# A change to a kernel

A Trainium2 kernel in raw Bass. Each change is traced through the code before it is run; then its result is given, and at the end why.

## The inputs

From the reference program:

~~~python
kernel_name = 'mk_xattn_ffn_d4_seqx_r8_c1eb67'
~~~

The reference program's inputs, by name, type and shape:

~~~text
x: float32 [4, 256, 256]
ctx_2048: float32 [4, 1601, 256]
pos_BxS2: int32 [4, 1601]
itok_BxS_4096_4607: int32 [4, 256]
L0_xattn_W_qkv: float32 [768, 256]
L0_xattn_W_o: float32 [256, 256]
L0_xattn_beta_q: float32 []
L0_xattn_beta_k: float32 []
L0_xattn_gate: float32 []
L0_xattn_log_tau: float32 []
L0_ffn_W1: float32 [8, 256, 512]
L0_ffn_b1: float32 [8, 512]
L0_ffn_W2: float32 [8, 512, 512]
L0_ffn_b2: float32 [8, 512]
L0_ffn_W3: float32 [8, 512, 256]
L0_ffn_b3: float32 [8, 256]
L0_ffn_Wg: float32 [256, 8]
L0_ffn_bg: float32 [8]
L1_xattn_Wq: float32 [2048, 256]
L1_xattn_Wk: float32 [512, 256]
L1_xattn_Wv: float32 [512, 256]
L1_xattn_Wo: float32 [256, 2048]
L1_xattn_q_norm_w: float32 [128]
L1_xattn_k_norm_w: float32 [128]
L1_ffn_weight: float32 [256, 256]
L1_ffn_scale_weight: float32 [256]
L1_ffn_bias: float32 [256]
L2_xattn_q_w: float32 [256, 256]
L2_xattn_q_b: float32 [256]
L2_xattn_k_w: float32 [256, 256]
L2_xattn_k_b: float32 [256]
L2_xattn_v_w: float32 [256, 256]
L2_xattn_v_b: float32 [256]
L2_xattn_k_img_w: float32 [256, 256]
L2_xattn_k_img_b: float32 [256]
L2_xattn_v_img_w: float32 [256, 256]
L2_xattn_v_img_b: float32 [256]
L2_xattn_o_w: float32 [256, 256]
L2_xattn_o_b: float32 [256]
L2_xattn_norm_q_w: float32 [256]
L2_xattn_norm_k_w: float32 [256]
L2_xattn_norm_k_img_w: float32 [256]
L2_ffn_Wg: float32 [256, 8]
L2_ffn_W1: float32 [8, 256, 352]
L2_ffn_W3: float32 [8, 256, 352]
L2_ffn_W2: float32 [8, 352, 256]
L2_ffn_sw1: float32 [256, 352]
L2_ffn_sw3: float32 [256, 352]
L2_ffn_sw2: float32 [352, 256]
L3_xattn_Wq: float32 [256, 2048]
L3_xattn_Wk: float32 [256, 512]
L3_xattn_Wv: float32 [256, 512]
L3_xattn_Wo: float32 [2048, 256]
L3_xattn_q_norm_w: float32 [128]
L3_xattn_k_norm_w: float32 [128]
L3_ffn_w_gate: float32 [256, 8]
L3_ffn_w_gate_up: float32 [8, 256, 256]
L3_ffn_w_down: float32 [8, 128, 256]
L3_ffn_w_sh_gate_up: float32 [256, 1024]
L3_ffn_w_sh_down: float32 [512, 256]
~~~

## The kernel

This version passes the check below. Parts that the changes do not touch are left out, as marked.

~~~python
from contextlib import ExitStack
import concourse.bass as bass
import numpy as np
from concourse import mybir
from concourse.alu_op_type import AluOpType as ALU
F32 = mybir.dt.float32
F32R = mybir.dt.float32r
I32 = mybir.dt.int32
U32 = mybir.dt.uint32
ACT = mybir.ActivationFunctionType
AX = mybir.AxisListType
P = 128
B, S, D = 4, 256, 256
CTX = 1601
CTXP = CTX + 1
DC = D // P
QT = S // P
TT = B * QT
CTILES = -(-CTX // P)
CLAST = CTX - (CTILES - 1) * P
TOPK_CTX = 54
HALVES = ((0, 0), (0, 1), (1, 0))
def flat2(a):
    return a.rearrange("p a b -> p (a b)")
class Step:
    def __init__(self, eng, sem):
        self.eng, self.sem, self.n = eng, sem, 0
    def __call__(self, ins):
        self.n += 1
        ins.then_inc(self.sem, 1)
        self.eng.wait_ge(self.sem, self.n)
class Stage:
# ... lines 33 to 39 left out
    def sb(self, name, shape, dt=F32):
        return self.ctx.enter_context(self.nc.sbuf_tensor(f"{self.name}_{name}", shape, dt))
    def sem(self, name):
        s = self.ctx.enter_context(self.nc.semaphore(f"{self.name}_{name}"))
        self.sems.append(s)
        return s
    def clear(self):
        nums = sorted(s.num for s in self.sems)
        starts = [n for n in nums if n - 1 not in nums]
        for a in starts:
            e = next(n for n in range(a, a + len(nums) + 1) if n not in nums)
            self.nc.sync.sem_clear(range(a, e))
        self.nc.all_engine_barrier()
# ... lines 53 to 55 left out
        with nc.Block(name="constants") as block:
            @block.sync
            def _(sp):
                load_first(sp)
# ... lines 60 to 69 left out
            def _(act):
                load_weights(act)
                act.wait_ge(made, 4)
                act.activation(m.ident_r[:, :], m.ident[:, :], ACT.Copy).then_inc(made, 1)
                act.activation(m.ones_r[:, :], m.onesf[:, :], ACT.Copy).then_inc(made, 1)
# ... lines 75 to 79 left out
def norm_block(nc, st, m, x_sb, zt_hi, zt_lo, tiles, x_src, sems, scratch, extra_loads=(), name="norm"):
    loaded, extra, dstep, var_ok, rstd_ok, turned, hi_done, lo_done = sems
    stats, mv, rstd, z = scratch
# ... lines 83 to 85 left out
    with nc.Block(name=name) as block:
        @block.sync
        def _(sp):
            if x_src is not None:
                sp.dma_start(x_sb[:, :, :], x_src).then_inc(loaded, 16)
            for dst, src in extra_loads:
                sp.dma_start(dst, src).then_inc(extra, 16)
            if extra_loads:
                sp.wait_ge(extra, 16 * len(extra_loads))
# ... lines 95 to 120 left out
        def _(pool):
            pool.wait_ge(var_ok, 1)
            pool.tensor_tensor(rstd[:, 1, :], rstd[:, 0, :], m.nhalf[:, 0:1].to_broadcast([P, tiles]),
                               ALU.pow).then_inc(rstd_ok, 1)
        @block.tensor
        def _(pe):
            for i, (c, t) in enumerate(slots):
                pe.wait_ge(dstep, 2 * tiles + t + 1)
                ins = pe.transpose(m.ps[:, i // per, (i % per) * P:(i % per + 1) * P],
                                   z[:, t, c * P:(c + 1) * P], m.ident[:, :])
                if i % per == per - 1:
                    ins.then_inc(turned, 1)
        @block.scalar
        def _(act):
            for k in range(n_banks):
                act.wait_ge(turned, k + 1)
                act.activation(zt_hi[:, :, :].rearrange("p c n -> p (c n)")[:, k * 512:(k + 1) * 512],
                               m.ps[:, k, :], ACT.Copy).then_inc(hi_done, 1)
def split_weights(nc, st, name, parts, arrived, w_hi, w_lo, more_loads=None, pool_work=None):
    with nc.Block(name=name) as block:
        @block.sync
        def _(sp):
            for (full, _halves, src), got in zip(parts, arrived):
                sp.dma_start(full, src).then_inc(got, 16)
            if more_loads is not None:
                more_loads(sp)
        if pool_work is not None:
            @block.gpsimd
            def _(pool):
                pool_work(pool)
        @block.scalar
        def _(act):
            for (full, halves, _src), got in zip(parts, arrived):
                act.wait_ge(got, 16)
                act.activation(halves[0], full, ACT.Copy).then_inc(w_hi, 1)
        @block.vector
        def _(dve):
            for i, (full, halves, _src) in enumerate(parts):
                dve.wait_ge(w_hi, i + 1)
                dve.tensor_tensor(halves[1], full, halves[0].bitcast(F32), ALU.subtract).then_inc(w_lo, 1)
    st.clear()
def memory_attention(nc, m, w):
# ... lines 163 to 173 left out
    with Stage(nc, "a0") as st:
        zt = [st.sb(f"zt{i}", [P, DC, S], F32R) for i in range(2)]
        ct = [st.sb(f"ct{i}", [P, DC, CTXP], F32R) for i in range(2)]
        stats, mv, rstd, z = (st.sb("stats", [P, QT, 6]), st.sb("mv", [P, QT, 2]), st.sb("rstd", [P, 2, QT]),
                              st.sb("z", [P, QT, D]))
        rows = [st.sb(f"rows{i}", [P, CTILES, D]) for i in range(3)]
        wf = st.sb("wf", [P, 2, DC * D])
        wr = [st.sb(f"wr{i}", [P, 2, DC * D], F32R) for i in range(2)]
# ... lines 182 to 195 left out
        w_scaled, w_hi, w_lo, kact, dstep, zeroed, coef_ok, var_ok, rstd_ok, z_ok = [
            st.sem(n) for n in "w_scaled w_hi w_lo kact dstep zeroed coef_ok var_ok rstd_ok z_ok".split()]
        item_ready, item_hi, item_rest, item_free, s_ready, raw_ok, neg_ok, exp_ok, mask_ok = [
            st.sem(n) for n in "item_ready item_hi item_rest item_free s_ready raw_ok neg_ok exp_ok mask_ok".split()]
        minus_ok, pt_turned, pt_ok, o_ready, o_hi, o_lo, y_ready, y_done = [
            st.sem(n) for n in "minus_ok pt_turned pt_ok o_ready o_hi o_lo y_ready y_done".split()]
        GATE, TAU, BQ, BK = range(4)
# ... lines 203 to 232 left out
        with nc.Block(name="a0_all") as block:
# ... lines 234 to 378 left out
                def high(b, task):
                    i = number(b, task)
                    (hi, _lo), width = parts(task)
                    act.wait_ge(item_ready, i + 1)
                    if task == ("CX", 0) and b:
                        act.wait_ge(ct_out, 32 * b)
                    act.activation(hi, bank(i)[:, 0:width], ACT.Copy).then_inc(item_hi, 1)
                def low(b, task):
                    i = number(b, task)
                    (_hi, lo), width = parts(task)
                    act.wait_ge(item_rest, i - NI + 1)
                    act.activation(lo, bank(i)[:, 0:width], ACT.Copy).then_inc(item_free, 1)
# ... lines 391 to 450 left out
            def _(pool):
                for i in range(2):
                    pool.memset(ct[i][:, :, CTX:CTXP].bitcast(F32), 0.0).then_inc(zeroed, 1)
                for b in range(B):
                    pool.wait_ge(var_ok, b + 1)
                    pool.tensor_tensor(rstd[:, 1, :], rstd[:, 0, :], m.nhalf[:, 0:1].to_broadcast([P, QT]),
                                       ALU.pow).then_inc(rstd_ok, 1)
# ... lines 458 to 468 left out
                def normalise(b):
                    dve.wait_ge(rstd_ok, b + 1)
                    if b:
                        dve.wait_ge(item_ready, number(b - 1, ("NX", 0)) + 1)
                    for q in range(QT):
                        dve.tensor_scalar(z[:, q, :], m.x[:, QT * b + q, :], mv[:, q, 0:1], rstd[:, 1, q:q + 1],
                                          ALU.subtract, ALU.mult).then_inc(z_ok, 1)
# ... lines 476 to 550 left out
HD = 128
KVH, REP = 4, 4
# ... lines 553 to 603 left out
def grouped_attention(nc, m, name, w, rope):
# ... lines 605 to 614 left out
    T = KT * NG
# ... lines 616 to 619 left out
    half = HD // 2
# ... lines 621 to 623 left out
        zt = [st.sb(f"zt{i}", [P, DC, S], F32R) for i in range(2)]
        ct = [st.sb(f"ct{i}", [P, DC, CTXP], F32R) for i in range(2)]
        stats = st.sb("stats", [P, QT, 6])
        mv = st.sb("mv", [P, QT, 2])
        rstd = st.sb("rstd", [P, 2, QT])
# ... lines 629 to 631 left out
        wf = [st.sb(f"wf{k}", [P, n]) for k, n in enumerate((DC * 2 * HD, DC * REP * HD, REP * D))]
        wr = [[st.sb(f"wr{k}{i}", [P, n], F32R) for i in range(2)]
              for k, n in enumerate((DC * 2 * HD, DC * REP * HD, REP * D))]
# ... lines 635 to 669 left out
        with nc.Block(name=f"{name}_once") as block:
# ... lines 671 to 1055 left out
                    def low(task, dst, hi, width):
                        src = begin(task)
                        dve.tensor_tensor(dst, src[:, 0:width], hi.bitcast(F32), ALU.subtract)\
                           .then_inc(item_free, 1)
# ... lines 1060 to 1080 left out
                    def products(rows, n, cos, sin):
                        bc = by_cos[:, 0:n * HD].rearrange("p (n i d) -> p n i d", n=n, i=2)
                        bs = by_sin[:, 0:n * HD].rearrange("p (n i d) -> p n i d", n=n, i=2)
                        dve.tensor_tensor(bs, rows, sin, ALU.mult)
                        step(dve.tensor_tensor(bc, rows, cos, ALU.mult))
# ... lines 1086 to 1215 left out
        with nc.Block(name=f"{name}_last") as block:
            @block.sync
            def _(sp):
                sp.wait_ge(x_done, QT)
                sp.dma_start(m.x[:, (B - 1) * QT:B * QT, :], x_b[:, :, :]).then_inc(stored, 16)
                sp.wait_ge(stored, 16)
# ... lines 1222 to 1239 left out
            def _(act):
                for k in range(2):
                    act.wait_ge(item_ready, k + 1)
                    act.activation(ot[0][:, k * 512:(k + 1) * 512], m.ps[:, 2 + k, :], ACT.Copy).then_inc(item_act, 1)
# ... lines 1244 to 1253 left out
NE = 8
TOK = B * S
HALF = 512
# ... lines 1257 to 1263 left out
        self.zt = [st.sb(f"zt{i}", [P, DC, TOK], F32R) for i in range(2)]
        self.scratch = (st.sb("stats", [P, TT, 6]), st.sb("mv", [P, TT, 2]), st.sb("rstd", [P, 2, TT]), self.z)
        self.nsem = [st.sem("n_" + n) for n in NORM_SEMS]
    def norm(self, nc, st, m, extra=()):
        norm_block(nc, st, m, self.x, self.zt[0], self.zt[1], TT, None, self.nsem, self.scratch, extra,
                   name=f"{st.name}_norm")
        st.clear()
class Gates:
    def __init__(self, st):
        self.wg_f = st.sb("wg_f", [P, DC, NE])
        self.wg = [st.sb(f"wg{i}", [P, DC, NE], F32R) for i in range(2)]
        self.bias = st.sb("gate_bias", [P, NE])
        self.logit = st.sb("logit", [P, TT, NE])
        self.prob = st.sb("prob", [P, TT, NE])
        self.row = st.sb("gate_row", [P, 2, TT])
        self.top = st.sb("top", [P, TT, 8])
        self.index = st.sb("index", [P, TT, 8], U32)
        self.index_f = st.sb("index_f", [P, TT, 8])
        self.iota_i = st.sb("iota_i", [P, NE], I32)
        self.iota = st.sb("iota", [P, NE])
        self.hot = st.sb("hot", [P, 2, TT, NE])
        self.sems = [st.sem("g_" + n) for n in ("split", "logits", "step", "shifted", "exped", "iota")]
    def route(self, nc, st, m, zt, comb, bias, topk, renorm):
        split, logits, dstep, shifted, exped, iota_ok = self.sems
        with nc.Block(name=f"{st.name}_route") as block:
            @block.scalar
            def _(act):
                act.activation(self.wg[0][:, :, :], self.wg_f[:, :, :], ACT.Copy).then_inc(split, 1)
                act.wait_ge(shifted, 1)
                act.activation(self.prob[:, :, :], self.logit[:, :, :], ACT.Exp).then_inc(exped, 1)
            @block.gpsimd
            def _(pool):
                pool.iota(self.iota_i[:, :], pattern=[[1, NE]], base=0, channel_multiplier=0).then_inc(iota_ok, 1)
# ... lines 1297 to 1310 left out
                def each(a):
                    return a.unsqueeze(2).to_broadcast([P, TT, NE])
# ... lines 1313 to 1354 left out
def gelu_experts(nc, m, w):
    H = 512
    HC = H // P
    NB, BS = SLOT_BLOCKS, SLOT_BLOCK
    BQ = BS // P
# ... lines 1360 to 1362 left out
    WN = cuts[4] + U
    with Stage(nc, "f0") as st:
        f = FfnBase(st, m)
        gates = Gates(st)
        comb = st.sb("comb", [P, TT, NE])
# ... lines 1368 to 1373 left out
        hot = st.sb("hot_both", [P, 2, TT, NE])
# ... lines 1375 to 1378 left out
        after = st.sb("after", [P, NB, NE])
        of_f, of = st.sb("of_f", [P, 2, NB]), st.sb("of", [P, NB], U32)
        wf = st.sb("wf", [P, 3, WN])
        wr = [st.sb(f"wr{i}", [P, cuts[4]], F32R) for i in range(2)]
        zb = st.sb("zb", [P, 2, BQ, D])
        zt = [st.sb(f"zt_b{i}", [P, DC, BS], F32R) for i in range(2)]
        full = st.sb("full", [P, 3, BS])
# ... lines 1386 to 1388 left out
        made, dstep, const_ok, hot_ok, counted, ranked, of_ok, slot_ok = [
            st.sem(n) for n in "made dstep const_ok hot_ok counted ranked of_ok slot_ok".split()]
        turned, copied, b3_ready, b3_done = [st.sem(n) for n in "turned copied b3_ready b3_done".split()]
        w_in, sent, fetched = m.w_in, m.sent, m.fetched
        z_in = [st.sem(f"z_in{i}") for i in range(2)]
        y_out = [st.sem(f"y_out{i}") for i in range(2)]
        w_hi, w_hi2, w_lo, t_ready, zt_hi, zt_lo, h_ready, hi_done, lo_done, full_done, y_ready, y_done, added = [
            st.sem(n) for n in ("w_hi w_hi2 w_lo t_ready zt_hi zt_lo h_ready hi_done lo_done full_done y_ready y_done "
                                "added").split()]
        with nc.Block(name="f0_fill") as block:
            @block.gpsimd
            def _(pool):
                pool.memset(got[:, 0, :], 0.0).then_inc(made, 1)
            @block.sync
            def _(sp):
                sp.wait_ge(made, 1)
                sp.dma_start(m.z_slots.rearrange("(p r) d -> p r d", p=P),
                             got[:, 0:1, :].to_broadcast([P, SLOTS // P, D])).then_inc(m.filled, 16)
# ... lines 1407 to 1412 left out
        with nc.Block(name="f0_experts") as block:
# ... lines 1414 to 1691 left out
def scaled_linear(nc, m, w):
    with Stage(nc, "f1") as st:
        f = FfnBase(st, m)
        wf = st.sb("wf", [P, DC, D])
        wr = [st.sb(f"wr{i}", [P, DC, D], F32R) for i in range(2)]
        scale = st.sb("scale", [P, D])
        bias = st.sb("bias", [P, D])
        w_full, w_hi, w_lo, y_ready, y_done, dstep = [
# ... lines 1700 to 1702 left out
        with nc.Block(name="f1_linear") as block:
# ... lines 1704 to 1717 left out
            def _(act):
                act.wait_ge(w_full, 1)
                act.activation(wr[0][:, :, :], wf[:, :, :], ACT.Copy).then_inc(w_hi, 1)
# ... lines 1721 to 1732 left out
class GatedUnits:
    def __init__(self, st, per):
        self.per = per
        self.wf = st.sb("u_wf", [P, 3, (DC * 2 + 2) * P])
        self.wr = [st.sb(f"u_wr{i}", [P, 3, (DC * 2 + 2) * P], F32R) for i in range(2)]
        self.act = st.sb("u_act", [P, 2, HALF])
        self.full = st.sb("u_full", [P, 2, HALF])
# ... lines 1740 to 1743 left out
    def first_loads(self, w):
        return [(self.wf[:, u, :], w[u, :, :]) for u in range(2)]
    def block(self, nc, m, f, src, weight, name, sizes, ahead):
        (in0, in1, in2, w_hi, w_lo, weight_ok, gu_ready, silu_done, full_done, hi_done, lo_done, y_ready,
         y_done) = self.sems
        per, GU, HT = self.per, DC * 2 * P, TT // 2
        arrived = (in0, in1, in2)
# ... lines 1751 to 1753 left out
        with nc.Block(name=name) as block:
            @block.sync
            def _(sp):
                for u in loads:
                    if u >= 3:
                        sp.wait_ge(w_lo, u - 2)
                    sp.dma_start(self.wf[:, u % 3, :], src(u)).then_inc(arrived[u % 3], 16)
                for u in loads[-2:] if ahead else []:
                    sp.wait_ge(arrived[u % 3], load_count(u))
            @block.scalar
            def _(act):
                def split(u):
                    if u >= 2:
                        act.wait_ge(arrived[u % 3], load_count(u))
                    if u >= 3:
                        act.wait_ge(y_ready, TT * (u - 2))
                    act.activation(self.wr[0][:, u % 3, :], self.wf[:, u % 3, :], ACT.Copy).then_inc(w_hi, 1)
                def hidden(u, hf):
                    i, r = 2 * u + hf, sizes[u]
                    act.wait_ge(gu_ready, i + 1)
                    if i >= 2:
                        act.wait_ge(full_done, i - 1)
                    act.activation(self.act[0:r, i % 2, :], m.ps[0:r, 2 * (i % 3), :], ACT.Silu).then_inc(silu_done, 1)
                    act.wait_ge(full_done, i + 1)
                    if u >= 2:
                        act.wait_ge(y_ready, TT * (u - 1))
                    act.activation(self.h[0][0:r, u % 2, hf * HALF:(hf + 1) * HALF], self.full[0:r, i % 2, :],
                                   ACT.Copy).then_inc(hi_done, 1)
# ... lines 1782 to 1788 left out
            def _(dve):
                if weight is not None:
                    dve.tensor_copy(self.weight[:, :, :], weight).then_inc(weight_ok, 1)
                def split(u):
                    dve.wait_ge(w_hi, u + 1)
                    dve.tensor_tensor(self.wr[1][:, u % 3, :], self.wf[:, u % 3, :],
                                      self.wr[0][:, u % 3, :].bitcast(F32), ALU.subtract).then_inc(w_lo, 1)
                def hidden(u, hf):
                    i, r = 2 * u + hf, sizes[u]
                    dve.wait_ge(silu_done, i + 1)
# ... lines 1799 to 1801 left out
                    dve.tensor_tensor(self.full[0:r, i % 2, :], self.act[0:r, i % 2, :],
                                      m.ps[0:r, 2 * (i % 3) + 1, :], ALU.mult).then_inc(full_done, 1)
                    dve.wait_ge(hi_done, i + 1)
                    cols = slice(hf * HALF, (hf + 1) * HALF)
                    dve.tensor_tensor(self.h[1][0:r, u % 2, cols], self.full[0:r, i % 2, :],
                                      self.h[0][0:r, u % 2, cols].bitcast(F32), ALU.subtract).then_inc(lo_done, 1)
                def outputs(u, hf):
                    for t in range(hf * HT, (hf + 1) * HT):
                        dve.wait_ge(y_ready, u * TT + t + 1)
                        y = m.ps[:, 6 + t % 2, 0:D]
                        if u and not t:
                            dve.wait_ge(y_done, u * TT)
# ... lines 1814 to 1819 left out
                        ins.then_inc(y_done, 1)
# ... lines 1821 to 1823 left out
                for u in range(per):
                    if u:
                        outputs(u - 1, 0)
# ... lines 1827 to 1829 left out
                    if u:
                        outputs(u - 1, 1)
                    hidden(u, 1)
                for hf in range(2):
                    outputs(per - 1, hf)
            @block.tensor
            def _(pe):
                def gate_up(u, hf):
                    i, r = 2 * u + hf, sizes[u]
                    pe.wait_ge(w_hi, u + 1)
                    pe.wait_ge(w_lo, u + 1)
                    if i >= 3:
                        pe.wait_ge(full_done, i - 2)
                    for part in range(2):
                        n = 0
                        for c in range(DC):
                            at = c * 2 * P + part * P
                            for s, v in ((0, 0), (1, 0), (0, 1)):
                                ins = pe.matmul(m.ps[0:r, 2 * (i % 3) + part, :], self.wr[v][:, u % 3, at:at + r],
                                                f.zt[s][:, c, hf * HALF:(hf + 1) * HALF],
                                                start=(n == 0), stop=(n == 3 * DC - 1))
                                n += 1
                    ins.then_inc(gu_ready, 1)
                def down(u, hf):
                    r = sizes[u]
                    pe.wait_ge(lo_done, 2 * u + hf + 1)
                    for t in range(hf * HT, (hf + 1) * HT):
                        if u * TT + t >= 2:
                            pe.wait_ge(y_done, u * TT + t - 1)
                        for n, (s, v) in enumerate(((0, 0), (0, 1), (1, 0))):
                            ins = pe.matmul(m.ps[:, 6 + t % 2, 0:D], self.h[s][0:r, u % 2, t * P:(t + 1) * P],
                                            self.wr[v][0:r, u % 3, GU:GU + D], start=(n == 0), stop=(n == 2))
                        ins.then_inc(y_ready, 1)
                for u in range(per):
                    for hf in range(2):
                        gate_up(u, hf)
                        if u:
# ... lines 1867 to 1894 stand in the diff
    SIZES = [min(P, H - a) for a in range(0, H, P)]
    HC = len(SIZES)
    DROPPED = 4.0 * TOK
    EPB = 4
    with Stage(nc, "f2") as st:
        f = FfnBase(st, m)
        gates = Gates(st)
        units = GatedUnits(st, HC)
# ... lines 1903 to 1912 left out
        hot = st.sb("hot_slots", [P, 2, NE * C], F32R)
        wf = st.sb("wf", [P, EPB, 2 * DC * H + HC * D])
# ... lines 1915 to 1920 left out
        flat_b = st.sb("flat_b", [P, TOK])
        taken = hot
        made, rstep, ranked, flat_ok, hot_ok, disp, xd_ok, fb_ready, fb_ok = [
            st.sem(n) for n in "made rstep ranked flat_ok hot_ok disp xd_ok fb_ready fb_ok".split()]
        xe_ok, g_ready, silu_ok, hid_ok, oe_ready, oe_hi, oe_lo, oe_kept, split_z, low_z, ones_ok = [
            st.sem(n) for n in ("xe_ok g_ready silu_ok hid_ok oe_ready oe_hi oe_lo oe_kept split_z "
                                "low_z ones_ok").split()]
        dt_ok, dt_used, y_done = [st.sem(n) for n in "dt_ok dt_used y_done".split()]
        f.norm(nc, st, m, [(flat2(gates.wg_f[:, :, :]), w["wg"])] + units.first_loads(w["units"])
               + [(wf[:, i, :], w["experts"][i, :, :]) for i in range(EPB - 1)])
        gates.route(nc, st, m, f.zt, None, False, 1, False)
        first = gates.hot[:, 0, :, :]
        with nc.Block(name="f2_dispatch") as block:
            @block.gpsimd
            def _(pool):
                pool.memset(upper[:, :], 1.0).then_inc(made, 1)
                pool.wait_ge(made, 1)
                pool.affine_select(out=upper[:, :], in_=upper[:, :], compare_op=ALU.is_ge, fill=0.0, base=0,
                                   pattern=[[1, P]], channel_multiplier=-1).then_inc(made, 1)
                pool.iota(slot_i[:, :], pattern=[[1, NE * C]], base=0, channel_multiplier=0).then_inc(made, 1)
                pool.iota(row_i[:, :], pattern=[[C, NE]], base=0, channel_multiplier=1).then_inc(made, 1)
            @block.tensor
            def _(pe):
                pe.wait_ge(ones_ok, 2)
# ... lines 1945 to 1965 left out
            def _(dve):
                step = Step(dve, rstep)
                dve.tensor_copy(first_r[:, :, :], first).then_inc(ones_ok, 1)
                dve.wait_ge(made, 4)
                dve.tensor_copy(upper_r[:, :], upper[:, :]).then_inc(ones_ok, 1)
# ... lines 1971 to 1992 left out
            def _(act):
                act.activation(z_r[0][:, :, :], f.z[:, :, :], ACT.Copy).then_inc(split_z, 1)
                act.wait_ge(disp, TT)
                for c in range(DC):
                    act.activation(xd[:, c, :], flat2(m.ps[:, 1 + 2 * c:3 + 2 * c, :]), ACT.Copy).then_inc(xd_ok, 1)
        st.clear()
        units.block(nc, m, f, lambda u: w["units"][u, :, :], None, "f2_shared", SIZES,
                    ahead=False)
        st.clear()
        BLOCKS = NE // EPB
        arrived = [st.sem(f"w_in{u}") for u in range(EPB)]
        with nc.Fori(0, BLOCKS) as e:
            with nc.Block(name="f2_experts") as block:
                @block.sync
                def _(sp):
                    def load(u, of):
                        sp.dma_start(wf[:, u, :], w["experts"][bass.ds(of * EPB + u, 1), :, :]
                                     .rearrange("a p n -> p (a n)")).then_inc(arrived[u], 16)
                    load(EPB - 1, e)
                    for u in range(EPB - 1):
                        sp.wait_ge(oe_ready, u + 1)
                        load(u, (e + 1) % BLOCKS)
                    for u in range(EPB - 1):
                        sp.wait_ge(arrived[u], 16)
                @block.tensor
                def _(pe):
                    def gate_up(u):
# ... lines 2020 to 2025 left out
                        for part in range(2):
                            for o, r in enumerate(SIZES):
                                for c in range(DC):
                                    at = (part * DC + c) * H + o * P
# ... lines 2030 to 2033 left out
                    def down(u):
                        if u >= 2:
                            pe.wait_ge(oe_lo, u - 1)
                        for o, r in enumerate(SIZES):
                            pe.wait_ge(hid_ok, HC * u + o + 1)
                            at = 2 * DC * H + o * D
# ... lines 2040 to 2089 left out
        with nc.Block(name="f2_combine") as block:
# ... lines 2091 to 2111 left out
def image_text_attention(nc, m, w):
# ... lines 2113 to 2127 left out
    with Stage(nc, "a2") as st:
        zt = [st.sb(f"zt{i}", [P, DC, S], F32R) for i in range(2)]
# ... lines 2130 to 2132 left out
        scratch = (st.sb("stats", [P, QT, 6]), st.sb("mv", [P, QT, 2]), st.sb("rstd", [P, 2, QT]), z)
        stats, mv, rstd, _z = scratch
        wide = [DC * 2 * D, DC * 2 * D, DC * D, DC * D]
        wr = [[st.sb(f"wr{k}{i}", [P, n], F32R) for i in range(2)] for k, n in enumerate(wide)]
# ... lines 2137 to 2157 left out
        w_in = [st.sem(f"w_in{i}") for i in range(4)]
        w_hi, w_lo, small_in, zeroed, dstep, pstep = [st.sem(n) for n in "w_hi w_lo small_in zeroed dstep pstep".split()]
        (kv_ready, kb_done, sq_done, rstd_ok, kn_done, hi_done, lo_done, turned, ev_a, ev_b) = [
            st.sem(n) for n in "kv_ready kb_done sq_done rstd_ok kn_done hi_done lo_done turned ev_a ev_b".split()]
# ... lines 2162 to 2191 left out
        wf = k_rows[:, :, :].rearrange("p t d -> p (t d)")
        at = [sum(wide[:k]) for k in range(5)]
        names = ("wkv_img", "wkv_txt", "wq", "wo")
        for lot in ((0, 1), (2, 3)):
            base = at[lot[0]]
# ... lines 2197 to 2207 left out
        with nc.Fori(0, B) as b:
            with nc.Block(name="a2_keys") as block:
# ... lines 2210 to 2325 left out
                def _(dve):
# ... lines 2327 to 2346 left out
                    def low(t):
# ... lines 2348 to 2402 left out
            with nc.Block(name="a2_attend") as block:
                @block.sync
                def _(sp):
                    nxt = (b + 1) % B
                    sp.dma_start(x_n[:, :, :], batch_tokens(m, nxt)).then_inc(x_in, 16)
                    for half, src in zip(ct, (m.ctx_hi, m.ctx_lo)):
                        sp.dma_start(flat2(half[:, :, :]).bitcast(F32), src[bass.ds(nxt, 1), :, :]
                                     .rearrange("a p n -> p (a n)")).then_inc(ct_in, 16)
                    sp.wait_ge(ct_in, 32)
                @block.gpsimd
                def _(pool):
                    pool.wait_ge(var_ok, 1)
                    pool.tensor_tensor(rstd[:, 1, :], rstd[:, 0, :], m.nhalf[:, 0:1].to_broadcast([P, QT]),
                                       ALU.pow).then_inc(nrstd_ok, 1)
# ... lines 2417 to 2512 left out
                def _(act):
# ... lines 2514 to 2521 left out
                    for n in range(TURNS):
# ... lines 2523 to 2525 left out
                        first = 4 + 2 * (n % 2)
# ... lines 2527 to 2537 left out
                def _(dve):
# ... lines 2539 to 2566 left out
                    def row_stats():
# ... lines 2568 to 2575 left out
                    def normalise():
                        dve.wait_ge(nrstd_ok, 1)
                        for q in range(QT):
                            dve.tensor_scalar(z[:, q, :], x_n[:, q, :], mv[:, q, 0:1], rstd[:, 1, q:q + 1],
                                              ALU.subtract, ALU.mult).then_inc(z_ok, 1)
# ... lines 2581 to 2607 left out
                    for q in range(QT):
                        dve.wait_ge(y_ready, q + 1)
                        dve.tensor_tensor(token_tile(m, b, q), token_tile(m, b, q), m.ps[:, 4 + q, 0:D], ALU.add)\
                           .then_inc(y_done, 1)
# ... lines 2612 to 2628 left out
def lay_units(gate, up, down):
    gate, up, down = (np.asarray(a) for a in (gate, up, down))
    n = -(-gate.shape[1] // P)
    out = np.zeros((n, P, 3 * 2 * P), np.float32)
    for u in range(n):
# ... lines 2634 to 2637 left out
        out[u, 0:e - a, 4 * P:] = down[a:e]
    return out
def lay_ffn(i):
# ... lines 2641 to 2650 left out
    down = np.zeros((NE, 3 * P, D), np.float32)
    down[:, 0:w2.shape[1]] = w2
    out["f2_experts"] = np.concatenate([by_partition(i["L2_ffn_W1"]), by_partition(i["L2_ffn_W3"]),
                                        by_partition(down)], axis=2)
# ... lines 2655 to 2657 left out
    I = sgu.shape[1] // 2
    out["f3_units"] = np.concatenate([lay_units(gu[e, :, 0:P], gu[e, :, P:], dn[e]) for e in range(NE)]
                                     + [lay_units(sgu[:, 0:I], sgu[:, I:], sdn)])
    return out
def lay_memory(i):
    wqkv = np.asarray(i["L0_xattn_W_qkv"])
    out = {"a0_wq": by_partition(wqkv[0:D].T), "a0_wo": by_partition(np.asarray(i["L0_xattn_W_o"]).T)}
    for n in ("gate", "log_tau", "beta_q", "beta_k"):
# ... lines 2666 to 2676 left out
def lay_out(i):
    out = {"x": i["x"], "ctx": i["ctx_2048"], "pos": i["pos_BxS2"], "tok": i["itok_BxS_4096_4607"],
           "inv_freq": (1.0 / 10000.0 ** (np.arange(0, HD, 2, dtype=np.float64) / HD)).astype(np.float32)}
    out |= lay_memory(i) | lay_image_text(i) | lay_ffn(i)
    out |= lay_gqa(i["L1_xattn_Wq"].T, i["L1_xattn_Wk"].T, i["L1_xattn_Wv"].T, i["L1_xattn_Wo"].T,
                   i["L1_xattn_q_norm_w"], i["L1_xattn_k_norm_w"], "a1")
# ... lines 2683 to 2689 stand in the diff
    gelu_experts(nc, m, of("f0_"))
    grouped_attention(nc, m, "a1", of("a1_") | {k: d[k] for k in ("pos", "tok", "inv_freq")}, True)
    scaled_linear(nc, m, of("f1_"))
# ... lines 2693 to 2699 stand in the diff
    with ExitStack() as ctx:
        m.ident = ctx.enter_context(nc.sbuf_tensor("ident", [P, P], F32))
        m.ident_r = ctx.enter_context(nc.sbuf_tensor("ident_r", [P, P], F32R))
        m.ones_r = ctx.enter_context(nc.sbuf_tensor("ones_r", [P, P], F32R))
        m.onesf = ctx.enter_context(nc.sbuf_tensor("onesf", [P, P], F32))
        m.nhalf = ctx.enter_context(nc.sbuf_tensor("nhalf", [P, 1], F32))
        m.ps = ctx.enter_context(nc.psum_tensor("ps", [P, 8, 512], F32))
        m.x_slots = ctx.enter_context(nc.sbuf_tensor("x_slots", [P, QT + TT, D], F32))
        m.x = m.x_slots[:, QT:QT + TT, :]
        m.ctx_hi = nc.dram_tensor("ctx_hi", (B, P, DC * CTXP), F32, kind="Internal").ap()
        m.ctx_lo = nc.dram_tensor("ctx_lo", (B, P, DC * CTXP), F32, kind="Internal").ap()
        m.z_slots = nc.dram_tensor("z_slots", (SLOTS, D), F32, kind="Internal").ap()
        m.y_slots = nc.dram_tensor("y_slots", (SLOTS, D), F32, kind="Internal").ap()
# ... lines 2713 to 2726 stand in the diff
    nc = bacc.Bacc("TRN2", target_bir_lowering=False, num_devices=1)
    arrays = {n: np.ascontiguousarray(a) for n, a in lay_out(inputs).items()}
    dram = {n: nc.dram_tensor(f"in_{n}", a.shape, mybir.dt.from_np(a.dtype), kind="ExternalInput").ap()
            for n, a in arrays.items()}
    out = nc.dram_tensor("out_0", (B, S, D), F32, kind="ExternalOutput").ap()
    build(nc, dram, out)
    r = run_bass_kernel_spmd(nc, [{f"in_{n}": a for n, a in arrays.items()}], core_ids=[0])
    return r.results[0]["out_0"]
~~~

## The check

Each version is built for the chip and then run in the instruction-level simulator with its race detector on. The run must end, and the outputs must be finite and agree with the reference within bounds. A version can fail by a data race, a semaphore race, a deadlock, NaN or inf, wrong values, a read of memory that it has not written, or a refusal by the build. The simulator fills memory that was never written with NaN and refuses most reads of bytes that still belong to an earlier tile.

## Change 1, to the kernel above

~~~diff
--- before.py
+++ after.py
@@ -1867,28 +1867,267 @@
                             down(u - 1, hf)
                 for hf in range(2):
                     down(per - 1, hf)
-def silu_experts(nc, m, w):
-    SHARED, PER = 4, 6
-    BLOCKS = (NE + SHARED) // PER
+def silu_experts(nc, m, w, out):
+    SHARED = 4
+    ORDER = [NE + k for k in range(SHARED)] + list(range(NE))
+    N = len(ORDER)
+    GU, UW, HT = DC * 2 * P, (DC * 2 + 2) * P, TT // 2
     with Stage(nc, "f3") as st:
-        f = FfnBase(st, m)
+        z = st.sb("z", [P, TT, D])
+        zt = [st.sb(f"zt{i}", [P, DC, TOK], F32R) for i in range(2)]
+        stats, mv, rstd = st.sb("stats", [P, TT, 6]), st.sb("mv", [P, TT, 2]), st.sb("rstd", [P, 2, TT])
         gates = Gates(st)
-        comb = st.sb("comb", [P, TT, NE + SHARED])
-        units = GatedUnits(st, PER)
-        ones_ok = st.sem("ones_ok")
-        f.norm(nc, st, m, [(flat2(gates.wg_f[:, :, :]), w["wg"])] + units.first_loads(w["units"]))
-        with nc.Block(name="f3_ones") as block:
+        comb = st.sb("comb", [P, TT, NE])
+        wf = st.sb("wf", [P, 3, UW])
+        wr = [st.sb(f"wr{i}", [P, 3, UW], F32R) for i in range(2)]
+        gate = st.sb("gate", [P, 2, HALF])
+        full = st.sb("full", [P, 2, HALF])
+        h = [st.sb(f"h{i}", [P, 2, TOK], F32R) for i in range(2)]
+        arrived = [st.sem(f"w_in{i}") for i in range(3)]
+        wg_in, dstep, var_ok, rstd_ok, z_ok, turned, zt_hi, zt_lo, wg_split, iota_ok = [
+            st.sem(n) for n in "wg_in dstep var_ok rstd_ok z_ok turned zt_hi zt_lo wg_split iota_ok".split()]
+        logits, taken, shifted, exped, w_hi, w_lo, gu_ready, silu_done, full_done, h_hi, h_lo, y_ready, y_done, moved = [
+            st.sem(n) for n in ("logits taken shifted exped w_hi w_lo gu_ready silu_done full_done h_hi h_lo y_ready "
+                                "y_done moved").split()]
+        def half(hf):
+            return slice(hf * HALF, (hf + 1) * HALF)
+        def products(i):
+            return m.ps[:, 2 * (i % 2), :], m.ps[:, 2 * (i % 2) + 1, :]
+        def y_bank(t):
+            return m.ps[:, 4 + t // 2, (t % 2) * D:(t % 2 + 1) * D]
+        def outputs_before(u, t):
+            return TT * (u - SHARED) + (t | 1) + 1
+        with nc.Block(name="f3_all") as block:
+            @block.sync
+            def _(sp):
+                def load(u):
+                    if u >= 3:
+                        sp.wait_ge(w_lo, u - 2)
+                    sp.dma_start(wf[:, u % 3, :], w["units"][ORDER[u], :, :]).then_inc(arrived[u % 3], 16)
+                load(0)
+                sp.dma_start(flat2(gates.wg_f[:, :, :]), w["wg"]).then_inc(wg_in, 16)
+                for u in range(1, N):
+                    load(u)
+                tiles_out = out.rearrange("b (t p) d -> p (b t) d", p=P)
+                for t in range(0, TT, 2):
+                    sp.wait_ge(y_done, TT * NE + t + 2)
+                    sp.dma_start(tiles_out[:, t:t + 2, :], m.x[:, t:t + 2, :]).then_inc(moved, 16)
+                sp.wait_ge(moved, 16 * (TT // 2))
+            @block.tensor
+            def _(pe):
+                def turn(hf):
+                    for c in range(DC):
+                        for t in range(HT):
+                            pe.wait_ge(z_ok, hf * HT + t + 1)
+                            ins = pe.transpose(m.ps[:, 2 * hf + c, t * P:(t + 1) * P],
+                                               z[:, hf * HT + t, c * P:(c + 1) * P], m.ident[:, :])
+                        ins.then_inc(turned, 1)
+                def gate_up(u, hf):
+                    i = 2 * u + hf
+                    pe.wait_ge(w_lo, u + 1)
+                    if u == 0:
+                        pe.wait_ge(zt_lo, DC * (hf + 1))
+                    if i >= 2:
+                        pe.wait_ge(full_done, i - 1)
+                    for part, bank in enumerate(products(i)):
+                        n = 0
+                        for c in range(DC):
+                            at = c * 2 * P + part * P
+                            for s, v in ((0, 0), (1, 0), (0, 1)):
+                                ins = pe.matmul(bank, wr[v][:, u % 3, at:at + P], zt[s][:, c, half(hf)],
+                                                start=(n == 0), stop=(n == 3 * DC - 1))
+                                n += 1
+                    ins.then_inc(gu_ready, 1)
+                def gate_logits():
+                    pe.wait_ge(wg_split, 2)
+                    for t in range(TT):
+                        n = 0
+                        for c in range(DC):
+                            for s, v in HALVES:
+                                ins = pe.matmul(m.ps[:, 7, t * NE:(t + 1) * NE], zt[s][:, c, t * P:(t + 1) * P],
+                                                gates.wg[v][:, c, :], start=(n == 0), stop=(n == 3 * DC - 1))
+                                n += 1
+                    ins.then_inc(logits, 1)
+                def down(u, hf):
+                    pe.wait_ge(h_lo, 2 * u + hf + 1)
+                    if u == 0 and hf:
+                        pe.wait_ge(taken, 1)
+                    for t in range(hf * HT, (hf + 1) * HT):
+                        if u >= SHARED:
+                            pe.wait_ge(y_done, outputs_before(u, t))
+                        for n, (s, v) in enumerate(HALVES):
+                            first = (t % 2 == 0 if u == 0 else u >= SHARED) and n == 0
+                            last = u >= SHARED - 1 and n == 2
+                            ins = pe.matmul(y_bank(t), h[s][:, u % 2, t * P:(t + 1) * P], wr[v][:, u % 3, GU:GU + D],
+                                            start=first, stop=last, skip_group_check=True)
+                        if u >= SHARED - 1:
+                            ins.then_inc(y_ready, 1)
+                turn(0)
+                turn(1)
+                for u in range(N):
+                    for hf in range(2):
+                        gate_up(u, hf)
+                        if u:
+                            down(u - 1, hf)
+                    if u == 0:
+                        gate_logits()
+                for hf in range(2):
+                    down(N - 1, hf)
+            @block.scalar
+            def _(act):
+                def rows_high(k):
+                    hf, c = divmod(k, DC)
+                    act.wait_ge(turned, k + 1)
+                    act.activation(zt[0][:, c, half(hf)], m.ps[:, k, :], ACT.Copy).then_inc(zt_hi, 1)
+                def split(u):
+                    act.wait_ge(arrived[u % 3], 16 * (u // 3 + 1))
+                    if u >= 3:
+                        act.wait_ge(gu_ready, 2 * u - 1)
+                    act.activation(wr[0][:, u % 3, :], wf[:, u % 3, :], ACT.Copy).then_inc(w_hi, 1)
+                def silu(i):
+                    act.wait_ge(gu_ready, i + 1)
+                    if i >= 2:
+                        act.wait_ge(full_done, i - 1)
+                    act.activation(gate[:, i % 2, :], products(i)[0], ACT.Silu).then_inc(silu_done, 1)
+                def high(i):
+                    u, hf = divmod(i, 2)
+                    act.wait_ge(full_done, i + 1)
+                    if u >= 2:
+                        act.wait_ge(gu_ready, i + 1)
+                    act.activation(h[0][:, u % 2, half(hf)], full[:, i % 2, :], ACT.Copy).then_inc(h_hi, 1)
+                split(0)
+                act.wait_ge(wg_in, 16)
+                act.activation(gates.wg[0][:, :, :], gates.wg_f[:, :, :], ACT.Copy).then_inc(wg_split, 1)
+                for k in range(2 * DC):
+                    rows_high(k)
+                for i in range(2 * N):
+                    silu(i)
+                    if i:
+                        high(i - 1)
+                    if i % 2 == 0 and i // 2 + 1 < N:
+                        split(i // 2 + 1)
+                    if i == 1:
+                        act.wait_ge(shifted, 1)
+                        act.activation(gates.prob[:, :, :], gates.logit[:, :, :], ACT.Exp).then_inc(exped, 1)
+                high(2 * N - 1)
             @block.gpsimd
             def _(pool):
-                pool.memset(comb[:, :, NE:], 1.0).then_inc(ones_ok, 1)
-        gates.route(nc, st, m, f.zt, comb, False, 2, True)
-        with nc.Fori(0, BLOCKS) as e:
-            def weights_of(u):
-                first = e * PER if u < PER else ((e + 1) % BLOCKS) * PER
-                return w["units"][bass.ds(first + u % PER, 1), :, :].rearrange("a p n -> p (a n)")
-            units.block(nc, m, f, weights_of, comb[:, :, bass.ds(e * PER, PER)].rearrange("p t e -> p e t"),
-                        "f3_units", [P] * PER, ahead=True)
-            st.clear()
+                def split(u):
+                    pool.wait_ge(w_hi, u + 1)
+                    pool.tensor_tensor(wr[1][:, u % 3, :], wf[:, u % 3, :], wr[0][:, u % 3, :].bitcast(F32),
+                                       ALU.subtract).then_inc(w_lo, 1)
+                def low(i):
+                    u, hf = divmod(i, 2)
+                    pool.wait_ge(h_hi, i + 1)
+                    pool.tensor_tensor(h[1][:, u % 2, half(hf)], full[:, i % 2, :],
+                                       h[0][:, u % 2, half(hf)].bitcast(F32), ALU.subtract).then_inc(h_lo, 1)
+                pool.iota(gates.iota_i[:, :], pattern=[[1, NE]], base=0, channel_multiplier=0).then_inc(iota_ok, 1)
+                for hf in range(2):
+                    pool.wait_ge(var_ok, hf + 1)
+                    rows = slice(hf * HT, (hf + 1) * HT)
+                    pool.tensor_tensor(rstd[:, 1, rows], rstd[:, 0, rows], m.nhalf[:, 0:1].to_broadcast([P, HT]),
+                                       ALU.pow).then_inc(rstd_ok, 1)
+                split(0)
+                for i in range(2 * N):
+                    if i % 2 == 0 and i // 2 + 1 < N:
+                        split(i // 2 + 1)
+                    low(i)
+            @block.vector
+            def _(dve):
+                step = Step(dve, dstep)
+                def row_stats(hf):
+                    rows = range(hf * HT, (hf + 1) * HT)
+                    for t in rows:
+                        ins = dve.bn_stats(stats[:, t, :], m.x[:, t, :])
+                    step(ins)
+                    for t in rows:
+                        ins = dve.bn_aggr(mv[:, t, :], stats[:, t, :])
+                    step(ins)
+                    dve.tensor_scalar(rstd[:, 0, hf * HT:(hf + 1) * HT], mv[:, hf * HT:(hf + 1) * HT, 1], 1e-5, None,
+                                      ALU.add).then_inc(var_ok, 1)
+                def normalise(hf):
+                    dve.wait_ge(rstd_ok, hf + 1)
+                    for t in range(hf * HT, (hf + 1) * HT):
+                        dve.tensor_scalar(z[:, t, :], m.x[:, t, :], mv[:, t, 0:1], rstd[:, 1, t:t + 1],
+                                          ALU.subtract, ALU.mult).then_inc(z_ok, 1)
+                def rows_low(k):
+                    hf, c = divmod(k, DC)
+                    dve.wait_ge(zt_hi, k + 1)
+                    dve.tensor_tensor(zt[1][:, c, half(hf)], m.ps[:, k, :], zt[0][:, c, half(hf)].bitcast(F32),
+                                      ALU.subtract).then_inc(zt_lo, 1)
+                def multiply(i):
+                    dve.wait_ge(silu_done, i + 1)
+                    if i >= 2:
+                        dve.wait_ge(h_lo, i - 1)
+                    dve.tensor_tensor(full[:, i % 2, :], gate[:, i % 2, :], products(i)[1], ALU.mult)\
+                       .then_inc(full_done, 1)
+                def each(a):
+                    return a.unsqueeze(2).to_broadcast([P, TT, NE])
+                def shift_logits():
+                    dve.wait_ge(logits, 1)
+                    dve.tensor_copy(gates.logit[:, :, :], m.ps[:, 7, 0:TT * NE].rearrange("p (t e) -> p t e", e=NE))\
+                       .then_inc(taken, 1)
+                    dve.wait_ge(taken, 1)
+                    step(dve.tensor_reduce(gates.row[:, 0, :], gates.logit[:, :, :], AX.X, ALU.max))
+                    dve.tensor_tensor(gates.logit[:, :, :], gates.logit[:, :, :], each(gates.row[:, 0, :]),
+                                      ALU.subtract).then_inc(shifted, 1)
+                def choose():
+                    row, prob, top = gates.row, gates.prob, gates.top
+                    dve.wait_ge(exped, 1)
+                    step(dve.tensor_reduce(row[:, 0, :], prob[:, :, :], AX.X, ALU.add))
+                    step(dve.reciprocal(row[:, 1, :], row[:, 0, :]))
+                    step(dve.tensor_tensor(prob[:, :, :], prob[:, :, :], each(row[:, 1, :]), ALU.mult))
+                    for t in range(TT):
+                        ins = dve.max(out=top[:, t, :], in_=prob[:, t, :])
+                    step(ins)
+                    for t in range(TT):
+                        ins = dve.max_index(out=gates.index[:, t, :], in_max=top[:, t, :], in_values=prob[:, t, :])
+                    step(ins)
+                    step(dve.tensor_copy(gates.index_f[:, :, :], gates.index[:, :, :]))
+                    step(dve.tensor_tensor(row[:, 0, :], top[:, :, 0], top[:, :, 1], ALU.add))
+                    step(dve.reciprocal(row[:, 1, :], row[:, 0, :]))
+                    step(dve.tensor_tensor(top[:, :, 0:2], top[:, :, 0:2],
+                                           row[:, 1, :].unsqueeze(2).to_broadcast([P, TT, 2]), ALU.mult))
+                    for k in range(2):
+                        step(dve.tensor_tensor(gates.hot[:, k, :, :], gates.iota[:, :].unsqueeze(1)
+                                               .to_broadcast([P, TT, NE]), each(gates.index_f[:, :, k]), ALU.is_equal))
+                    for k in range(2):
+                        step(dve.tensor_tensor(gates.hot[:, k, :, :], gates.hot[:, k, :, :], each(top[:, :, k]),
+                                               ALU.mult))
+                    step(dve.tensor_tensor(comb[:, :, :], gates.hot[:, 0, :, :], gates.hot[:, 1, :, :], ALU.add))
+                def outputs(u, hf):
+                    for t in range(hf * HT, (hf + 1) * HT):
+                        dve.wait_ge(y_ready, TT * (u - SHARED + 1) + t + 1)
+                        if u >= SHARED:
+                            dve.wait_ge(y_done, TT * (u - SHARED) + t + 1)
+                            ins = dve.scalar_tensor_tensor(out=m.x[:, t, :], in0=y_bank(t),
+                                                           scalar=comb[:, t, ORDER[u]:ORDER[u] + 1], in1=m.x[:, t, :],
+                                                           op0=ALU.mult, op1=ALU.add)
+                        else:
+                            ins = dve.tensor_tensor(m.x[:, t, :], m.x[:, t, :], y_bank(t), ALU.add)
+                        ins.then_inc(y_done, 1)
+                row_stats(0)
+                row_stats(1)
+                normalise(0)
+                normalise(1)
+                for k in range(2 * DC):
+                    rows_low(k)
+                dve.wait_ge(wg_split, 1)
+                dve.tensor_tensor(gates.wg[1][:, :, :], gates.wg_f[:, :, :], gates.wg[0][:, :, :].bitcast(F32),
+                                  ALU.subtract).then_inc(wg_split, 1)
+                dve.wait_ge(iota_ok, 1)
+                step(dve.tensor_copy(gates.iota[:, :], gates.iota_i[:, :]))
+                for i in range(2 * N):
+                    u, hf = divmod(i, 2)
+                    multiply(i)
+                    if u >= SHARED:
+                        outputs(u - 1, hf)
+                    if i == 1:
+                        shift_logits()
+                    if i == 2:
+                        choose()
+                for hf in range(2):
+                    outputs(N - 1, hf)
 def capacity_experts(nc, m, w):
     C = TOK // NE
     H = 352
@@ -2683,7 +2922,7 @@
     out |= lay_gqa(i["L3_xattn_Wq"], i["L3_xattn_Wk"], i["L3_xattn_Wv"], i["L3_xattn_Wo"],
                    i["L3_xattn_q_norm_w"], i["L3_xattn_k_norm_w"], "a3")
     return out
-def run_layers(nc, m, d):
+def run_layers(nc, m, d, out):
     def of(name):
         return {k[3:]: v for k, v in d.items() if k.startswith(name)}
     memory_attention(nc, m, of("a0_") | {"ctx": d["ctx"], "x": d["x"].rearrange("b (t p) d -> (b t) (p d)", p=P)})
@@ -2693,7 +2932,7 @@
     image_text_attention(nc, m, of("a2_"))
     capacity_experts(nc, m, of("f2_"))
     grouped_attention(nc, m, "a3", of("a3_"), False)
-    silu_experts(nc, m, of("f3_"))
+    silu_experts(nc, m, of("f3_"), out)
 def build(nc, dram, out):
     class m:
         pass
@@ -2713,14 +2952,7 @@
         m.filled, m.sent = (ctx.enter_context(nc.semaphore(n)) for n in ("filled", "sent"))
         m.w_in = [ctx.enter_context(nc.semaphore(f"expert_in{i}")) for i in range(3)]
         m.fetched = [ctx.enter_context(nc.semaphore(f"fetched{i}")) for i in range(8)]
-        run_layers(nc, m, dram)
-        with Stage(nc, "xout") as st:
-            moved = st.sem("moved")
-            with nc.Block(name="x_out") as block:
-                @block.sync
-                def _(sp):
-                    sp.dma_start(out.rearrange("b (t p) d -> p (b t) d", p=P), m.x).then_inc(moved, 16)
-                    sp.wait_ge(moved, 16)
+        run_layers(nc, m, dram, out)
 def kernel(**inputs):
     import concourse.bacc as bacc
     from concourse.bass_utils import run_bass_kernel_spmd
~~~

### Trace

1. Hunks in order.
 - `silu_experts` is rewritten with its own stage "f3". It has buffers z, zt, stats, comb [P,8,8], wf/wr with three slots of 768 columns, gate, full and h, new semaphores, and one block "f3_all". PSUM banks 0-3 hold turns and products, banks 4-7 hold `y_bank`, and bank 7 also holds the logits.
 - The shared units come first through `ORDER` = 8..11, 0..7, with N = 12. They accumulate in PSUM.
 - The lo splits of the unit weights and of h move to gpsimd.
 - `run_layers` takes `out`. The `xout` stage goes, and the output DMAs now sit in f3 in four pieces of two tiles.

2. Space and operands. wf takes 9216 B, wr 18432, h 16384, zt 16384, z 8192, and gate and full 4096 each. That is no more than the removed FfnBase, GatedUnits and larger comb needed. Gpsimd touches only SBUF: `wr`, `wf`, `full`, `h`, `rstd`, `m.nhalf`, `iota_i`. `scalar_tensor_tensor` has one PSUM tensor input and one SBUF tensor input, which the one-PSUM-input rule allows. The units array holds 8 experts and then 4 shared slices of 768 columns, so index 8+k is in range.

3. Start of the block. Each half's `row_stats` raises `var_ok`, and gpsimd answers with `rstd_ok`. `normalise` raises `z_ok` to 8. `turn(0)` writes banks 0 and 1, and `turn(1)` writes banks 2 and 3. `rows_high(k)` and then `rows_low(k)` read bank k, in sequence through `zt_hi`. Does `gate_up(0,0)` overwrite bank 0 too early? `pe.wait_ge(zt_lo, DC * (hf + 1))` gives 2, so banks 0 and 1 are free. hf=1 waits for 4, so banks 2 and 3 are free as well.

4. Weight slots. Load u=3 waits `w_lo` 1, by which point both readers of wf slot 0 are done, since gpsimd followed `w_hi`. ACT `split(3)` waits `gu_ready` 5, which is gate_up(2,0). On PE that comes after down(0,1), the last reader of slot 0, and matmuls complete in program order. At u=11 the wait is 21, gate_up(10,0), which is after down(8,1). `arrived[u%3]` expects 16*(u//3+1), and no later load on that semaphore is issued before the earlier one has been consumed.

5. gate, full and h. `silu(i)` waits `full_done` i-1, and `multiply(i)` waits `h_lo` i-1, so full[i%2] is free. `high(4)` waits `gu_ready` 5. The former reader of h slot 0 was down(0,0), issued after gate_up(1,0) and before gate_up(1,1), so it is done. High(23) waits 24 in the same way.

6. Can the engines lock? gate_up(i) is preceded on PE by down of index i-3, which needs low(i-3) and so high(i-3), run at ACT trip i-2. Gpsimd at even i needs ACT's split(i/2+1). That split needs `gu_ready` i+1, which silu(i) has already met. For trip 1, ACT waits `shifted`; DVE reaches it after multiply(1), and PE runs `gate_logits` right after gate_up(0,1) with `wg_split` at 2. At trip 8, outputs(3,0) needs down(3,0), hence high(6), which ACT ran at trip 7. The last is outputs(11,1), after the tail calls. No cycle appears.

7. Router. Logits lie in bank 7, columns 0-63, as closed groups with one increment at the end. `shift_logits` copies them out and raises `taken`. Down(0,1) holds at `pe.wait_ge(taken, 1)`, which comes before bank 7 is rewritten. `wg_split` gets its second increment only after a wait on the first. comb is complete at trip 2 through `step`, long before outputs(4,0) at trip 10.

8. Accumulation flags. At u=0 an even t starts and clears the bank's bits. The odd t has no start, finds its bits clear and overwrites. u=1..3 add. For u>=4 each tile starts afresh after its bank neighbour's group has closed, and only bits are cleared, not data. The values come out right.

9. Bank sharing in 4-7. `y_bank(0)` is bank 4 columns 0-255 and `y_bank(1)` is bank 4 columns 256-511. Before writing, unit 4 waits `y_done` (t|1)+1: 2 for both t=0 and t=1. Unit 11, t=6 waits 56+8=64, i.e. outputs(10,7). So a write waits for both reads of the previous unit. What of the opposite direction, a read of the even tile against the write of the odd one?

10. Unit 3: down(3,0) finishes t=0 and does `ins.then_inc(y_ready, 1)`, giving y_ready=1. PE goes straight on to t=1, because `if u >= SHARED` is false. DVE in outputs(3,0) has `dve.wait_ge(y_ready, TT * (u - SHARED + 1) + t + 1)` = 1, and then reads `y_bank(0)` in bank 4 while PE writes bank 4 columns 256-511, all four quadrants. No semaphore orders that read with the matmuls of t=1.
 Unit 4, t=1: its wait of 2 was already met at t=0, so again nothing holds PE, and DVE needs only y_ready 9. Unit 11, t=6 needs 71, while t=7 is still being written.
 The PSUM section of the Trainium skill states that TensorE writing and VectorE reading one bank and quadrant at once collide even at disjoint columns, and that guarding must go by bank. Nothing here closes it, since the (t|1) appears only on PE's side.

11. Output. Total y_done is 8*9=72. The DMA for t=0 waits 66 and t=6 waits 72, matching outputs(11), and `moved` ends at 64. Removing xout leaves no wait orphaned.

12. Weighing. Slots, values and progress hold. What stands is the unordered access of banks 4-7 in every unit from 3 on, met first at outputs(3,0), t=0 against down(3,0), t=1. DVE is normally already waiting there, so the overlap is likely. The forecast is a PSUM bank conflict, with some doubt whether the detector looks beyond overlapping bytes.

Verdict before the run: it fails with a data race (chance of passing: 24 in 100).

### Result

The version failed with a data race.

~~~text
PsumBankConflict: PSUM bank conflict (core 0): DVE READ(ps) and the earlier PE WRITE(ps) both use PSUM bank 4, partitions 0-31, and nothing orders them: the earlier instruction is PE instruction #18419 and engine DVE is only synchronized with PE instructions through #18416.
Prior Instruction I-40799 :  PE Matmult out=[dt.float32@ps_set+2304:[[4096, 128], [1, 256]]] in=[dt.float32r@f3_wr0_set+512:[[2304, 128], [1, 256]], dt.float32r@f3_h1_set+1152:[[2048, 128], [1, 128]]] start_tensor_calc=False stop_tensor_calc=True tile_size=(128, 128) tile_position=(0, 0)  update:S[f3_y_ready]++1
Current Instruction I-41687 : DVE TensorTensor wait:S[f3_y_ready]>=1 out=[dt.float32@x_slots_set+512:[[2560, 128], [1, 256]]] in=[dt.float32@x_slots_set+512:[[2560, 128], [1, 256]], dt.float32@ps_set+2048:[[4096, 128], [1, 256]]] op=AluOpType.add  update:S[f3_y_done]++1
~~~

## Why change 1 failed

Another version passed the same check. Against the failing version:

~~~diff
--- before.py
+++ after.py
@@ -2097,7 +2097,7 @@
                     step(dve.tensor_tensor(comb[:, :, :], gates.hot[:, 0, :, :], gates.hot[:, 1, :, :], ALU.add))
                 def outputs(u, hf):
                     for t in range(hf * HT, (hf + 1) * HT):
-                        dve.wait_ge(y_ready, TT * (u - SHARED + 1) + t + 1)
+                        dve.wait_ge(y_ready, TT * (u - SHARED + 1) + (t | 1) + 1)
                         if u >= SHARED:
                             dve.wait_ge(y_done, TT * (u - SHARED) + t + 1)
                             ins = dve.scalar_tensor_tensor(out=m.x[:, t, :], in0=y_bank(t),
~~~

At unit 3 (the last shared one), `down(3, 0)` finishes t=0 and raises `y_ready` to 1. For t=1 the guard `if u >= SHARED` is false, so PE issues three more matmuls into `y_bank(1)`, which is bank 4, columns 256-511.

In `outputs(3, 0)`, DVE waits `TT * (u - SHARED + 1) + t + 1` = 1 and reads `y_bank(0)`, bank 4, columns 0-255. The message gives `ps_set+2304` for the write and `ps_set+2048` for the read. DVE is synchronized through PE #18416 against #18419, which are exactly the three matmuls of t=1.

The deciding rule is in the PSUM skill page and the message: two engines on one bank and quadrant need an order even when their columns are disjoint.

The repair's `(t | 1) + 1` makes the even tile's read wait for both writes (2 at unit 3, 10 at unit 4, 72 at the end). `outputs_before` already keeps the next unit's writes behind both reads. Together they cure the fault.

A chip could be harmed too. By the skill page, overlapping accesses raise `PSUM_COLLISION`, and colliding reads mostly return wrong data. Whether they overlap depends on timing (chip: not run).

The trace in hindsight. Step 10 decided it, naming `outputs(3,0)`, t=0 against `down(3,0)`, t=1, in bank 4, the pair that the message prints. Its later values recount as well: `y_ready` 9 for unit 4, t=0, and 71 for unit 11, t=6.



The result settles step 12's doubt "whether the detector looks beyond overlapping bytes": it reports by bank and partitions. The space comparison in step 2 rested partly on left-out lines, since the old h buffers are not printed. That DVE is "normally already waiting" was a guess about timing. The passing version supports the closures of steps 3 to 9 and 11 in the simulator only.

To carry over. When two output tiles are packed into one PSUM bank and share a quadrant, check the order both ways: the writer must wait for the read of the tile that it overwrites and be ordered with the read of the other tile, and the read of the first tile must be ordered with the second tile's matmuls: either the reader waits until they are done, or they wait for the read.
